# A change to a kernel

A Trainium2 kernel in raw Bass. Each change is traced through the code before it is run; then its result is given, and at the end why.

## The inputs

The reference program's inputs, by name, type and shape:

~~~text
x: float32 [64, 256, 512]
ctx_768: float32 [64, 256, 384]
L0_xattn_W_text: float32 [512, 512]
L0_xattn_b_text: float32 [512]
L0_xattn_W_audio: float32 [384, 512]
L0_xattn_b_audio: float32 [512]
L0_xattn_W_out: float32 [512, 512]
L0_xattn_b_out: float32 [512]
L0_xattn_g1: float32 [512]
L0_xattn_beta1: float32 [512]
L0_xattn_g2: float32 [512]
L0_xattn_beta2: float32 [512]
L0_xattn_g_out: float32 [512]
L0_xattn_beta_out: float32 [512]
~~~

## The kernel

This version passes the check below. Parts that the changes do not touch are left out, as marked.

~~~python
from contextlib import ExitStack
import numpy as np
import concourse.bass as bass
from concourse import mybir
F32 = mybir.dt.float32
F32R = mybir.dt.float32r
ALU = mybir.AluOpType
ACT = mybir.ActivationFunctionType
AX_X = mybir.AxisListType.X
P = 128
EPS = 1e-5
def cross_attention_kernel(nc, x_rows, xT, c_rows, cT, w_text, b_text, w_audio, b_audio, w_out, b_out,
                           g1, beta1, g2, beta2, g_out, beta_out, out):
    N, T, D = x_rows.shape[0], x_rows.shape[2], x_rows.shape[3]
    DC = c_rows.shape[3]
    H = w_text.shape[1]
    NB = 2
    LT = ST = T // NB
    L = S = LT * P
    DT, CT, HT = D // P, DC // P, H // P
    assert D == H == 4 * P and LT == ST == 2 and T == HT == DT and NB * L == 512 and N >= 6 and N % 2 == 0
    SCALE = float(1.0 / np.sqrt(np.float32(H)))
    with ExitStack() as stack:
        def sb(name, shape, dt=F32):
            return stack.enter_context(nc.sbuf_tensor(name, shape, dt))
        def bank(name):
            return stack.enter_context(nc.psum_tensor(name, [P, 512], F32))
        def sem(name):
            return stack.enter_context(nc.semaphore(name))
        ident = sb("ident", [P, P])
        neg_half, neg_one = sb("neg_half", [P, T]), sb("neg_one", [P, 1])
# ... lines 32 to 41 left out
        g1_col, beta1_col = sb("g1_col", [P, HT]), sb("beta1_col", [P, HT])
        g2_col, beta2_col = sb("g2_col", [P, HT]), sb("beta2_col", [P, HT])
        xT_in, cT_in = sb("xT_in", [P, DT, T * P]), sb("cT_in", [P, CT, T * P])
        c_kept = sb("c_kept", [P, T, DC])
        c_hi, c_lo = sb("c_hi", [P, T, DC], F32R), sb("c_lo", [P, T, DC], F32R)
        y_rows = [sb(f"y_rows{n}", [P, T, H]) for n in range(2)]
        xT_hi, xT_lo = sb("xT_hi", [P, DT, T * P], F32R), sb("xT_lo", [P, DT, T * P], F32R)
# ... lines 49 to 53 left out
        probs = sb("probs", [P, T, S])
        pT_hi, pT_lo = sb("pT_hi", [P, NB, ST * L], F32R), sb("pT_lo", [P, NB, ST * L], F32R)
        pcT_hi, pcT_lo = sb("pcT_hi", [P, CT, T * P], F32R), sb("pcT_lo", [P, CT, T * P], F32R)
        k_ssq, q_ssq = sb("k_ssq", [P, T]), sb("q_ssq", [P, T])
        k_ve, q_ve = sb("k_ve", [P, T]), sb("q_ve", [P, T])
        k_rs, q_rs = sb("k_rs", [P, T]), sb("q_rs", [P, T])
        y_bn, y_mv = sb("y_bn", [P, T, 6]), sb("y_mv", [P, T, 2])
        y_sc = sb("y_sc", [P, T, 3])
        row_max, neg_max = sb("row_max", [P, T]), sb("neg_max", [P, T])
        row_sum, row_inv = sb("row_sum", [P, T]), sb("row_inv", [P, T])
        wide = [bank(f"wide{t}") for t in range(T)]
        turn = [bank(f"turn{n}") for n in range(2)]
        score = [bank(f"score{b}") for b in range(NB)]
        wa_stage, wt_stage, wo_stage, waT_stage = k_cols, q_cols, y_rows[1], y_rows[0]
        wa_loaded, wo_loaded, wt_loaded = sem("wa_loaded"), sem("wo_loaded"), sem("wt_loaded")
        columns_loaded, rows_loaded = sem("columns_loaded"), sem("rows_loaded")
        x_loaded, c_loaded = sem("x_loaded"), sem("c_loaded")
        xT_loaded, cT_loaded = sem("xT_loaded"), sem("cT_loaded")
        stored = [sem(f"stored{t}") for t in range(T)]
        passed = sem("passed")
# ... lines 74 to 77 left out
        wt_hi_made, wt_split = sem("wt_hi_made"), sem("wt_split")
# ... lines 79 to 81 left out
        wao_done, wao_hi_made, wao_split = sem("wao_done"), sem("wao_hi_made"), sem("wao_split")
        bao_done, bao_made = sem("bao_done"), sem("bao_made")
        k_done, q_done, out_done = sem("k_done"), sem("q_done"), sem("out_done")
        k_sum_turned, q_sum_turned, pT_done = sem("k_sum_turned"), sem("q_sum_turned"), sem("pT_done")
        k_rs_spread, q_rs_spread = sem("k_rs_spread"), sem("q_rs_spread")
        score_done, pc_done = sem("score_done"), sem("pc_done")
        xT_hi_made, cT_hi_made = sem("xT_hi_made"), sem("cT_hi_made")
        k_centred, k_squared = sem("k_centred"), sem("k_squared")
        q_centred, q_squared, y_normed = sem("q_centred"), sem("q_squared"), sem("y_normed")
        kT_hi_made, qT_hi_made = sem("kT_hi_made"), sem("qT_hi_made")
        probs_made, pT_hi_made, pc_hi_made = sem("probs_made"), sem("pT_hi_made"), sem("pc_hi_made")
        xT_split, cT_split, pT_split, pc_split = sem("xT_split"), sem("cT_split"), sem("pT_split"), sem("pc_split")
        k_added, k_summed, k_ssq_made = sem("k_added"), sem("k_summed"), sem("k_ssq_made")
        q_added, q_summed, q_ssq_made = sem("q_added"), sem("q_summed"), sem("q_ssq_made")
        k_normed, q_normed = sem("k_normed"), sem("q_normed")
        kT_split, qT_split = sem("kT_split"), sem("qT_split")
        y_summed, y_stats, y_moments = sem("y_summed"), sem("y_stats"), sem("y_moments")
        max_made, neg_max_made, sums_inverted = sem("max_made"), sem("neg_max_made"), sem("sums_inverted")
        k_paired, q_paired = sem("k_paired"), sem("q_paired")
        k_var, q_var, y_var = sem("k_var"), sem("q_var"), sem("y_var")
        k_rstd, q_rstd, y_rstd = sem("k_rstd"), sem("q_rstd"), sem("y_rstd")
        y_scales = sem("y_scales")
        c_hi_made, c_split, x_biased = sem("c_hi_made"), sem("c_split"), sem("x_biased")
# ... lines 105 to 107 left out
        def wait(eng, semaphore, value):
            if not isinstance(value, int) or value > 0:
                eng.wait_ge(semaphore, value)
        def wait_apart(eng, semaphore, value):
            if not isinstance(value, int) or value > 0:
                eng.wait_ge(semaphore, value)
                eng.sem_inc(passed, 1)
# ... lines 115 to 124 left out
        def _(sp):
            def load_cT(i):
                sp.dma_start(cT_in[:], cT[i]).then_inc(cT_loaded, 16)
            def load_xT(i):
                sp.dma_start(xT_in[:], xT[i]).then_inc(xT_loaded, 16)
            def load_c(i):
                sp.dma_start(c_kept[:], c_rows[i]).then_inc(c_loaded, 16)
            def load_x(i, odd, t):
                sp.dma_start(y_rows[odd][:, t, :], x_rows[i, :, t, :]).then_inc(x_loaded, 16)
            sp.dma_start(wa_stage[:, 0:CT, :], w_audio.rearrange("(t p) h -> p t h", p=P)).then_inc(wa_loaded, 16)
            load_cT(0)
            columns = [(ba_col, b_audio), (bt_col, b_text), (g1_col, g1), (beta1_col, beta1),
# ... lines 137 to 146 left out
            def store_y(j, odd, t):
                wait_apart(sp, y_ready, T * j + t + 1)
                sp.dma_start(out[j, :, t, :], y_rows[odd][:, t, :]).then_inc(stored[t], 16)
            def step(i, odd, first=False, last=False):
                if not isinstance(i, int) or i >= 2:
                    store_y(i - 2, odd, 2)
                    store_y(i - 2, odd, 3)
                if not first:
                    wait_apart(sp, c_split, T * i)
                load_c(i)
                if not last:
                    wait_apart(sp, cT_split, CT * (i + 1))
                    load_cT(i + 1)
                if first:
                    wait_apart(sp, xT_split, DT)
                    load_xT(1)
                    sp.wait_ge(wao_done, CT)
                elif isinstance(i, int) and i == 1:
                    sp.wait_ge(bao_done, 1)
                for t in range(T):
                    if not isinstance(i, int) or i >= 2:
                        wait_apart(sp, stored[t], 16 * (i - 1))
                    load_x(i, odd, t)
                if not first and not last:
                    wait_apart(sp, xT_split, DT * (i + 1))
                    load_xT(i + 1)
                if not first:
                    store_y(i - 1, 1 - odd, 0)
                    store_y(i - 1, 1 - odd, 1)
            run_steps(sp, step)
            store_y(N - 2, 0, 2)
            store_y(N - 2, 0, 3)
            for t, by, count in ((0, 1, 1), (2, 1, 2), (1, 0, 1), (3, 1, 3)):
                sp.wait_ge(last_ready[by], count)
                sp.dma_start(out[N - 1, :, t, :], y_rows[1][:, t, :]).then_inc(stored[t], 16)
            for t in range(T):
                sp.wait_ge(stored[t], 16 * N)
        @block.tensor
        def _(pe):
# ... lines 186 to 194 left out
            def transposes(to, blocks):
                for m, b in enumerate(blocks):
                    done = nc.tensor.transpose(to[:, m * P:(m + 1) * P], b, ident[:])
                return done
# ... lines 199 to 205 left out
            def project_q(i, h):
                pe.wait_ge(k_centred, HT * i + h + 1)
                cols = slice(h * P, (h + 1) * P)
                terms = [(wt_hi[:, d, cols], wt_lo[:, d, cols], xT_hi[:, d, :], xT_lo[:, d, :]) for d in range(DT)]
                product(wide[h][:], terms, xT_split if h == 0 else None, DT * i).then_inc(q_done, 1)
            def turn_sum(i, to, summed, turned):
                pe.wait_ge(summed, i + 1)
                transposes(to, [square_sum[:, t * P:(t + 1) * P] for t in range(T)]).then_inc(turned, 1)
            def spread_rs(i, to, rs, rstd, spread):
                pe.wait_ge(rstd, i + 1)
                transposes(to, [rs[:, t:t + 1].broadcast_to([P, P]) for t in range(T)]).then_inc(spread, 1)
            def turn_p(j, b):
                pe.wait_ge(probs_made, T * j + LT * (b + 1))
                transposes(turn[b], [probs[:, LT * b + l, s * P:(s + 1) * P] for s in range(ST) for l in range(LT)]
                           ).then_inc(pT_done, 1)
            def scores(i, b, l):
                at = LT * b + l
# ... lines 223 to 250 left out
            def output(j, t):
                for d in range(CT):
                    output_part(j, t, d)
# ... lines 254 to 275 left out
            pe.wait_ge(wa_split, CT)
            def step(i, odd, first=False, last=False):
                j = i - 1
                project_k(i, 0)
                if not first:
                    turn_p(j, 0)
                project_k(i, 1)
                if not first:
                    turn_p(j, 1)
                project_k(i, 2)
                project_k(i, 3)
                if first:
                    pe.wait_ge(wt_split, DT)
                project_q(i, 0)
                if not first:
                    pe.wait_ge(pT_split, NB * j + 1)
                turn_sum(i, turn[0], k_summed, k_sum_turned)
                project_q(i, 1)
                spread_rs(i, turn[0], k_rs, k_rstd, k_rs_spread)
                project_q(i, 2)
                project_q(i, 3)
                if first:
                    fold_weights(0)
                else:
# ... lines 300 to 332 left out
            pe.wait_ge(q_centred, HT * N)
            output(N - 2, T - 1)
            turn_p(N - 1, 1)
            for b in range(NB):
                for d in range(CT):
                    if b == 0 and d == 2:
                        pe.wait_ge(pT_split, NB * (N - 1) + 1)
                    probs_context(N - 1, d, range(b, b + 1))
            for t in range(T):
                output(N - 1, t)
        @block.scalar
        def _(act):
            def xT_high(i, d):
                act.wait_ge(xT_loaded, 16 * (i + 1))
                wait(act, q_done, T * i)
                nc.scalar.copy(xT_hi[:, d, :], xT_in[:, d, :]).then_inc(xT_hi_made, 1)
            def cT_high(i, d):
                act.wait_ge(cT_loaded, 16 * (i + 1))
                wait(act, k_done, T * i)
                nc.scalar.copy(cT_hi[:, d, :], cT_in[:, d, :]).then_inc(cT_hi_made, 1)
            def pT_high(j, b):
                act.wait_ge(pT_done, NB * j + b + 1)
                wait(act, pc_done, CT * j)
                nc.scalar.copy(pT_hi[:, b, :], turn[b][:]).then_inc(pT_hi_made, 1)
            def pc_high(j, d):
                act.wait_ge(pc_done, CT * j + d + 1)
                wait(act, out_done, T * j)
                of = (score[0], score[1], turn[0])[d]
                nc.scalar.copy(pcT_hi[:, d, :], of[:]).then_inc(pc_hi_made, 1)
# ... lines 362 to 365 left out
            def k_centre(i, h):
                wait(act, kT_split, HT * (i - 1) + h + 1)
                wait(act, q_summed, i)
                centre(k_cols, h, bac_col, k_done, i, k_centred, k_squared)
            def q_centre(i, h):
                wait(act, qT_split, HT * (i - 1) + h + 1)
                act.wait_ge(k_summed, i + 1)
                centre(q_cols, h, btc_col, q_done, i, q_centred, q_squared)
            def k_high(i, h):
                act.wait_ge(k_normed, HT * i + h + 1)
                nc.scalar.activation(kT_hi[:, h, :], k_cols[:, h, :], ACT.Identity,
                                     bias=beta2_col[:, h:h + 1]).then_inc(kT_hi_made, 1)
            def q_high(i, h):
                act.wait_ge(q_normed, HT * i + h + 1)
                nc.scalar.activation(qT_hi[:, h, :], q_cols[:, h, :], ACT.Identity,
                                     bias=beta1_col[:, h:h + 1]).then_inc(qT_hi_made, 1)
            def y_norm(j, odd, t):
                act.wait_ge(y_scales, T * j + t + 1)
                nc.scalar.activation(y_rows[odd][:, t, :], y_rows[odd][:, t, :], ACT.Identity,
                                     scale=y_sc[:, t, 0:1], bias=y_sc[:, t, 1:2]).then_inc(y_normed, 1)
            def exponentials(i, b):
# ... lines 387 to 389 left out
                for l in range(LT):
                    at = LT * b + l
                    nc.scalar.activation(probs[:, at, :], score[b][:, l * S:(l + 1) * S], ACT.Exp,
                                         scale=SCALE, bias=neg_max[:, at:at + 1],
                                         accum_out=row_sum[:, at:at + 1]).then_inc(probs_made, 1)
            def wao_high(d):
                act.wait_ge(wao_done, d + 1)
                nc.scalar.copy(wao_hi[:, d, :], wide[d][:]).then_inc(wao_hi_made, 1)
# ... lines 398 to 411 left out
            waT_copy(3)
            act.wait_ge(wa_split, CT)
            act.wait_ge(b_centred, 2)
            def step(i, odd, first=False, last=False):
                j = i - 1
                if not first:
                    pT_high(j, 0)
                k_centre(i, 0)
                if not isinstance(i, int) or i >= 2:
                    y_norm(i - 2, odd, 2)
                if not first:
                    pT_high(j, 1)
                xT_high(i, 0)
                k_centre(i, 1)
                k_centre(i, 2)
                xT_high(i, 1)
                xT_high(i, 2)
                if not isinstance(i, int) or i >= 2:
                    y_norm(i - 2, odd, 3)
                xT_high(i, 3)
                k_centre(i, 3)
                if first:
                    act.wait_ge(wt_split, DT)
                q_centre(i, 0)
                q_centre(i, 1)
                k_high(i, 0)
                k_high(i, 1)
                q_centre(i, 2)
                k_high(i, 2)
                k_high(i, 3)
                q_centre(i, 3)
                if first:
                    wao_high(0)
                    wao_high(1)
                else:
                    for d in range(CT):
                        pc_high(j, d)
                for h in range(HT):
                    q_high(i, h)
                if first:
                    wao_high(2)
                if not last:
                    cT_high(i + 1, 0)
                    cT_high(i + 1, 1)
                    cT_high(i + 1, 2)
                if not first:
                    y_norm(j, 1 - odd, 0)
                exponentials(i, 0)
                if not first:
                    y_norm(j, 1 - odd, 1)
                exponentials(i, 1)
            run_steps(act, step)
            for b in range(NB):
                pT_high(N - 1, b)
            y_norm(N - 2, 0, 2)
            for d in range(CT):
                pc_high(N - 1, d)
            y_norm(N - 2, 0, 3)
# ... lines 470 to 472 left out
        def _(dve):
            def low(to, whole, hi):
                return nc.vector.tensor_tensor(to, whole, hi.bitcast(F32), ALU.subtract)
            def xT_low(i, d):
                dve.wait_ge(xT_hi_made, DT * i + d + 1)
                low(xT_lo[:, d, :], xT_in[:, d, :], xT_hi[:, d, :]).then_inc(xT_split, 1)
            def cT_low(i, d):
                dve.wait_ge(cT_hi_made, CT * i + d + 1)
                low(cT_lo[:, d, :], cT_in[:, d, :], cT_hi[:, d, :]).then_inc(cT_split, 1)
            def pT_low(j, b):
                dve.wait_ge(pT_hi_made, NB * j + b + 1)
                low(pT_lo[:, b, :], turn[b][:], pT_hi[:, b, :]).then_inc(pT_split, 1)
            def pc_low(j, d):
                dve.wait_ge(pc_hi_made, CT * j + d + 1)
                of = (score[0], score[1], turn[0])[d]
                low(pcT_lo[:, d, :], of[:], pcT_hi[:, d, :]).then_inc(pc_split, 1)
            def add_square(i, paired, squared, added):
                dve.wait_ge(paired, i + 1)
                dve.wait_ge(squared, HT * i + 3)
                nc.vector.tensor_tensor(squares[:, 2, :], squares[:, 0, :], squares[:, 2, :],
                                        ALU.add).then_inc(added, 1)
            def sum_squares(i, squared, added, summed, sum_turned, before):
                wait(dve, sum_turned, before)
                dve.wait_ge(added, i + 1)
                dve.wait_ge(squared, HT * (i + 1))
                nc.vector.tensor_tensor(square_sum[:], squares[:, 2, :], squares[:, 3, :],
                                        ALU.add).then_inc(summed, 1)
            def sum_rows(i, of, turned, ssq, made):
                dve.wait_ge(turned, i + 1)
                nc.vector.reduce_sum(ssq[:], of[:].rearrange("p (t f) -> p t f", t=T), AX_X).then_inc(made, 1)
# ... lines 503 to 513 left out
            def k_norm(i, h):
                norm(i, h, turn[0], k_cols, g2_col, k_centred, k_rs_spread, k_normed)
            def q_norm(i, h):
                norm(i, h, turn[1], q_cols, g1_col, q_centred, q_rs_spread, q_normed)
            def k_low(i, h):
                shifted_low(i, h, kT_lo, kT_hi, k_cols, beta2_col, kT_hi_made, kT_split)
# ... lines 520 to 528 left out
            def y_stat(j, odd, t):
                dve.wait_ge(y_summed, T * j + t + 1)
                nc.vector.bn_stats(y_bn[:, t, :], y_rows[odd][:, t, :]).then_inc(y_stats, 1)
            def y_moment(j, t):
                wait_apart(dve, y_stats, T * j + t + 1)
                nc.vector.bn_aggr(y_mv[:, t, :], y_bn[:, t, :]).then_inc(y_moments, 1)
            def maxima(i, b):
                tiles = slice(LT * b, LT * (b + 1))
                dve.wait_ge(score_done, NB * i + b + 1)
                nc.vector.reduce_max(row_max[:, tiles], score[b][:].rearrange("p (l s) -> p l s", l=LT),
                                     AX_X).then_inc(max_made, 1)
                dve.wait_ge(max_made, NB * i + b + 1)
                nc.vector.tensor_scalar(neg_max[:, tiles], row_max[:, tiles], -SCALE, None,
                                        ALU.mult).then_inc(neg_max_made, 1)
            def invert_sums(j):
                dve.wait_ge(probs_made, T * (j + 1))
                nc.vector.reciprocal(row_inv[:], row_sum[:]).then_inc(sums_inverted, 1)
            def finish_last(t):
                rows = y_rows[1][:, t, :]
                dve.wait_ge(y_normed, T * (N - 1) + t + 1)
                nc.vector.tensor_tensor(rows, rows, go_row[:], ALU.mult).then_inc(last_scaled[1], 1)
                dve.wait_ge(last_scaled[1], max(t, 1))
                nc.vector.tensor_tensor(rows, rows, betao_row[:], ALU.add).then_inc(last_ready[1], 1)
# ... lines 552 to 578 left out
            dve.wait_ge(b_mean_made, 1)
            for n, (to, of) in enumerate(((bac_col, ba_col), (btc_col, bt_col))):
                nc.vector.tensor_scalar(to[:], of[:], b_mean[:, n:n + 1], None, ALU.add).then_inc(b_centred, 1)
            dve.wait_ge(wt_loaded, 16)
            weights_means(wt_stage, DT, wt_mean, wt_summed, wt_mean_made)
            def step(i, odd, first=False, last=False):
                j = i - 1
                if not first:
                    invert_sums(j)
                    pT_low(j, 0)
                    pT_low(j, 1)
                xT_low(i, 0)
                if first:
                    for d in range(DT):
                        weights_low(wt_lo, wt_hi, wt_stage, d, wt_mean, wt_hi_made, wt_split)
                xT_low(i, 1)
                xT_low(i, 2)
                add_square(i, k_paired, k_squared, k_added)
                xT_low(i, 3)
                sum_squares(i, k_squared, k_added, k_summed, q_sum_turned, i)
                sum_rows(i, turn[0], k_sum_turned, k_ssq, k_ssq_made)
                k_norm(i, 0)
                k_norm(i, 1)
                k_low(i, 0)
                k_norm(i, 2)
                k_norm(i, 3)
                k_low(i, 1)
                add_square(i, q_paired, q_squared, q_added)
                k_low(i, 2)
                sum_squares(i, q_squared, q_added, q_summed, k_sum_turned, i + 1)
                k_low(i, 3)
                if not first:
                    pc_low(j, 0)
                sum_rows(i, turn[1], q_sum_turned, q_ssq, q_ssq_made)
                if not first:
                    pc_low(j, 1)
                    pc_low(j, 2)
# ... lines 616 to 631 left out
                    y_sum(j, 1 - odd, 1)
                if not last:
                    cT_low(i + 1, 0)
                if not first:
                    y_stat(j, 1 - odd, 0)
                    y_stat(j, 1 - odd, 1)
                    y_moment(j, 0)
                if not last:
                    cT_low(i + 1, 1)
                if not first:
                    y_moment(j, 1)
                    y_sum(j, 1 - odd, 2)
                    if not last:
                        y_sum(j, 1 - odd, 3)
                if not last:
                    cT_low(i + 1, 2)
                maxima(i, 0)
                maxima(i, 1)
                if not first:
                    y_stat(j, 1 - odd, 2)
                    if not last:
                        y_stat(j, 1 - odd, 3)
                    y_moment(j, 2)
                    if not last:
                        y_moment(j, 3)
            run_steps(dve, step)
# ... lines 658 to 673 left out
                finish_last(t)
        @block.gpsimd
        def _(pool):
            def scales(i, t, moments, mv, sc, var, rstd, made):
                at = T * i + t + 1
                wait_apart(pool, moments, at)
                nc.gpsimd.tensor_scalar(sc[:, t, 2:3], mv[:, t, 1:2], EPS, 1.0, ALU.add, ALU.mult).then_inc(var, 1)
                pool.wait_ge(var, at)
                nc.gpsimd.tensor_tensor(sc[:, t, 0:1], sc[:, t, 2:3], neg_half[:, 0:1], ALU.pow).then_inc(rstd, 1)
                wait_apart(pool, rstd, at)
                nc.gpsimd.tensor_scalar(sc[:, t, 1:2], mv[:, t, 0:1], sc[:, t, 0:1], neg_one[:, 0:1],
                                        ALU.mult, ALU.mult).then_inc(made, 1)
            def pair_squares(i, squared, paired):
                pool.wait_ge(squared, HT * i + 2)
                nc.gpsimd.tensor_tensor(squares[:, 0, :], squares[:, 0, :], squares[:, 1, :],
                                        ALU.add).then_inc(paired, 1)
            def row_rstd(i, ssq_made, ssq, ve, rs, var, rstd):
                wait_apart(pool, ssq_made, i + 1)
                nc.gpsimd.tensor_scalar(ve[:], ssq[:], 1.0 / H, EPS, ALU.mult, ALU.add).then_inc(var, 1)
                pool.wait_ge(var, i + 1)
                nc.gpsimd.tensor_tensor(rs[:], ve[:], neg_half[:], ALU.pow).then_inc(rstd, 1)
            def y_scale(j, t):
                scales(j, t, y_moments, y_mv, y_sc, y_var, y_rstd, y_scales)
            def split_c(i, t):
                if t == 0:
                    wait_apart(pool, c_loaded, 16 * (i + 1))
                    wait_apart(pool, pc_done, CT * i)
                nc.gpsimd.tensor_scalar(c_hi[:, t, :], c_kept[:, t, :], 1.0, 1.0, ALU.mult,
                                        ALU.mult).then_inc(c_hi_made, 1)
                pool.wait_ge(c_hi_made, T * i + t + 1)
                nc.gpsimd.tensor_tensor(c_lo[:, t, :], c_kept[:, t, :], c_hi[:, t, :].bitcast(F32),
                                        ALU.subtract).then_inc(c_split, 1)
            def bias_x(i, odd):
                wait_apart(pool, x_loaded, 16 * T * (i + 1))
                wait_apart(pool, x_biased, 16 * i)
                nc.gpsimd.dma_start(y_rows[odd][:], bao_row[:].rearrange("p (o h) -> p o h", o=1).broadcast_to([P, T, H]),
                                    accum_op=ALU.add).then_inc(x_biased, 16)
# ... lines 711 to 726 left out
            nc.gpsimd.affine_select(out=ident[:], in_=ident[:], compare_op=ALU.not_equal, fill=1.0, base=0,
                                    pattern=[[-1, P]], channel_multiplier=1).then_inc(ident_made, 1)
            nc.gpsimd.memset(ones[:], 1.0).then_inc(ident_made, 1)
            pool.wait_ge(wt_mean_made, 1)
            for d in range(DT):
                nc.gpsimd.tensor_scalar(wt_hi[:, d, :], wt_stage[:, d, :], wt_mean[:, d:d + 1], 1.0, ALU.add,
                                        ALU.mult).then_inc(wt_hi_made, 1)
            def step(i, odd, first=False, last=False):
                j = i - 1
                pair_squares(i, k_squared, k_paired)
                if not isinstance(i, int) or i >= 2:
                    finish_y(i - 2, odd, 2)
                    finish_y(i - 2, odd, 3)
                row_rstd(i, k_ssq_made, k_ssq, k_ve, k_rs, k_var, k_rstd)
                if not first:
                    bias_x(i, odd)
                pair_squares(i, q_squared, q_paired)
                row_rstd(i, q_ssq_made, q_ssq, q_ve, q_rs, q_var, q_rstd)
                if first:
                    pool.wait_ge(bao_made, 1)
                    pool.wait_ge(wao_done, CT)
                    bias_x(i, odd)
                for t in range(T):
                    split_c(i, t)
                if not first:
                    y_scale(j, 0)
                    y_scale(j, 1)
                    finish_y(j, 1 - odd, 0)
                    y_scale(j, 2)
                    y_scale(j, 3)
                    finish_y(j, 1 - odd, 1)
            run_steps(pool, step)
            for t in (2, 3):
                finish_y(N - 2, 0, t)
            for t in range(T):
                y_scale(N - 1, t)
            finish_last(1)
_INS = ["L0_xattn_W_text", "L0_xattn_b_text", "L0_xattn_W_audio", "L0_xattn_b_audio",
        "L0_xattn_W_out", "L0_xattn_b_out", "L0_xattn_g1", "L0_xattn_beta1", "L0_xattn_g2", "L0_xattn_beta2",
        "L0_xattn_g_out", "L0_xattn_beta_out"]
def kernel(**inputs):
# ... lines 768 to 773 left out
    B, L, D = x.shape
    DC = ctx.shape[2]
    N, TOK = B // 2, 2 * L
    T = TOK // P
# ... lines 778 to 784 left out
    for name, of in laid_out + [(name, inputs[name]) for name in _INS]:
        a = _np.ascontiguousarray(of)
        arrays[f"in_{name}"] = a
        args.append(nc.dram_tensor(f"in_{name}", a.shape, _mybir.dt.from_np(a.dtype), kind="ExternalInput").ap())
    out = nc.dram_tensor("out", arrays["in_x_rows"].shape, _mybir.dt.float32, kind="ExternalOutput").ap()
# ... lines 790 to 794 left out
~~~

## The check

Each version is built for the chip and then run in the instruction-level simulator with its race detector on. The run must end, and the outputs must be finite and agree with the reference within bounds. A version can fail by a data race, a semaphore race, a deadlock, NaN or inf, wrong values, a read of memory that it has not written, or a refusal by the build. The simulator fills memory that was never written with NaN and refuses most reads of bytes that still belong to an earlier tile. The race detector takes semaphore waits and drains, with what follows from them, as order. Queue order serves between TensorE's matmuls and transposes, except in the row-tile case below; on another engine it does not order a compute instruction's write after an earlier compute instruction's read, whatever the distance. It also counts as data races, when nothing orders them, two engines on one PSUM bank and 32-partition quadrant, reads included; two matmuls from different row tiles of one tiling mode into one bank and quadrant; and two Pool instructions in which different Q7 cores both read or both write the same 16 partitions, the cores being counted from each operand's start partition. A wait on an engine's compute instruction covers its earlier compute instructions. Most reads of SBUF or PSUM bytes last written under another tensor's name are refused, padding included.

## Change 1, to the kernel above

~~~diff
--- before.py
+++ after.py
@@ -59,7 +59,7 @@
         k_rs, q_rs = sb("k_rs", [P, T]), sb("q_rs", [P, T])
         y_bn, y_mv = sb("y_bn", [P, T, 6]), sb("y_mv", [P, T, 2])
         y_sc = sb("y_sc", [P, T, 3])
-        row_max, neg_max = sb("row_max", [P, T]), sb("neg_max", [P, T])
+        neg_max = sb("neg_max", [P, T])
         row_sum, row_inv = sb("row_sum", [P, T]), sb("row_inv", [P, T])
         wide = [bank(f"wide{t}") for t in range(T)]
         turn = [bank(f"turn{n}") for n in range(2)]
@@ -86,6 +86,7 @@
         k_rs_spread, q_rs_spread = sem("k_rs_spread"), sem("q_rs_spread")
         score_done, pc_done = sem("score_done"), sem("pc_done")
         xT_hi_made, cT_hi_made = sem("xT_hi_made"), sem("cT_hi_made")
+        xT_negated = sem("xT_negated")
         k_centred, k_squared = sem("k_centred"), sem("k_squared")
         q_centred, q_squared, y_normed = sem("q_centred"), sem("q_squared"), sem("y_normed")
         kT_hi_made, qT_hi_made = sem("kT_hi_made"), sem("qT_hi_made")
@@ -96,7 +97,7 @@
         k_normed, q_normed = sem("k_normed"), sem("q_normed")
         kT_split, qT_split = sem("kT_split"), sem("qT_split")
         y_summed, y_stats, y_moments = sem("y_summed"), sem("y_stats"), sem("y_moments")
-        max_made, neg_max_made, sums_inverted = sem("max_made"), sem("neg_max_made"), sem("sums_inverted")
+        q_scaled, neg_max_made, sums_inverted = sem("q_scaled"), sem("neg_max_made"), sem("sums_inverted")
         k_paired, q_paired = sem("k_paired"), sem("q_paired")
         k_var, q_var, y_var = sem("k_var"), sem("q_var"), sem("y_var")
         k_rstd, q_rstd, y_rstd = sem("k_rstd"), sem("q_rstd"), sem("y_rstd")
@@ -147,35 +148,30 @@
             def store_y(j, odd, t):
                 wait_apart(sp, y_ready, T * j + t + 1)
                 sp.dma_start(out[j, :, t, :], y_rows[odd][:, t, :]).then_inc(stored[t], 16)
+            load_c(0)
             def step(i, odd, first=False, last=False):
-                if not isinstance(i, int) or i >= 2:
-                    store_y(i - 2, odd, 2)
-                    store_y(i - 2, odd, 3)
-                if not first:
-                    wait_apart(sp, c_split, T * i)
-                load_c(i)
                 if not last:
                     wait_apart(sp, cT_split, CT * (i + 1))
                     load_cT(i + 1)
-                if first:
-                    wait_apart(sp, xT_split, DT)
-                    load_xT(1)
+                    wait_apart(sp, xT_hi_made, i + 1)
+                    load_xT(i + 1)
+                if first:
                     sp.wait_ge(wao_done, CT)
                 elif isinstance(i, int) and i == 1:
                     sp.wait_ge(bao_done, 1)
+                else:
+                    for t in range(T):
+                        store_y(i - 2, odd, t)
                 for t in range(T):
                     if not isinstance(i, int) or i >= 2:
                         wait_apart(sp, stored[t], 16 * (i - 1))
                     load_x(i, odd, t)
-                if not first and not last:
-                    wait_apart(sp, xT_split, DT * (i + 1))
-                    load_xT(i + 1)
-                if not first:
-                    store_y(i - 1, 1 - odd, 0)
-                    store_y(i - 1, 1 - odd, 1)
+                if not last:
+                    wait_apart(sp, c_split, T * (i + 1))
+                    load_c(i + 1)
             run_steps(sp, step)
-            store_y(N - 2, 0, 2)
-            store_y(N - 2, 0, 3)
+            for t in range(T):
+                store_y(N - 2, 0, t)
             for t, by, count in ((0, 1, 1), (2, 1, 2), (1, 0, 1), (3, 1, 3)):
                 sp.wait_ge(last_ready[by], count)
                 sp.dma_start(out[N - 1, :, t, :], y_rows[1][:, t, :]).then_inc(stored[t], 16)
@@ -207,7 +203,9 @@
                 pe.wait_ge(k_centred, HT * i + h + 1)
                 cols = slice(h * P, (h + 1) * P)
                 terms = [(wt_hi[:, d, cols], wt_lo[:, d, cols], xT_hi[:, d, :], xT_lo[:, d, :]) for d in range(DT)]
-                product(wide[h][:], terms, xT_split if h == 0 else None, DT * i).then_inc(q_done, 1)
+                if h == 0:
+                    pe.wait_ge(xT_split, 16 * (i + 1))
+                product(wide[h][:], terms).then_inc(q_done, 1)
             def turn_sum(i, to, summed, turned):
                 pe.wait_ge(summed, i + 1)
                 transposes(to, [square_sum[:, t * P:(t + 1) * P] for t in range(T)]).then_inc(turned, 1)
@@ -216,7 +214,7 @@
                 transposes(to, [rs[:, t:t + 1].broadcast_to([P, P]) for t in range(T)]).then_inc(spread, 1)
             def turn_p(j, b):
                 pe.wait_ge(probs_made, T * j + LT * (b + 1))
-                transposes(turn[b], [probs[:, LT * b + l, s * P:(s + 1) * P] for s in range(ST) for l in range(LT)]
+                transposes(score[b], [probs[:, LT * b + l, s * P:(s + 1) * P] for s in range(ST) for l in range(LT)]
                            ).then_inc(pT_done, 1)
             def scores(i, b, l):
                 at = LT * b + l
@@ -276,23 +274,19 @@
             pe.wait_ge(wa_split, CT)
             def step(i, odd, first=False, last=False):
                 j = i - 1
-                project_k(i, 0)
-                if not first:
-                    turn_p(j, 0)
-                project_k(i, 1)
-                if not first:
-                    turn_p(j, 1)
-                project_k(i, 2)
-                project_k(i, 3)
+                for h in range(HT):
+                    project_k(i, h)
                 if first:
                     pe.wait_ge(wt_split, DT)
                 project_q(i, 0)
-                if not first:
-                    pe.wait_ge(pT_split, NB * j + 1)
                 turn_sum(i, turn[0], k_summed, k_sum_turned)
                 project_q(i, 1)
                 spread_rs(i, turn[0], k_rs, k_rstd, k_rs_spread)
+                if not first:
+                    turn_p(j, 0)
                 project_q(i, 2)
+                if not first:
+                    turn_p(j, 1)
                 project_q(i, 3)
                 if first:
                     fold_weights(0)
@@ -342,10 +336,17 @@
                 output(N - 1, t)
         @block.scalar
         def _(act):
-            def xT_high(i, d):
+            def xT_high(i):
                 act.wait_ge(xT_loaded, 16 * (i + 1))
                 wait(act, q_done, T * i)
-                nc.scalar.copy(xT_hi[:, d, :], xT_in[:, d, :]).then_inc(xT_hi_made, 1)
+                nc.scalar.copy(xT_hi[:], xT_in[:]).then_inc(xT_hi_made, 1)
+            def xT_minus(i):
+                act.wait_ge(xT_hi_made, i + 1)
+                nc.scalar.mul(xT_lo[:], xT_hi[:].bitcast(F32), -1.0).then_inc(xT_negated, 1)
+            def c_high(i):
+                act.wait_ge(c_loaded, 16 * (i + 1))
+                wait(act, pc_done, CT * i)
+                nc.scalar.copy(c_hi[:], c_kept[:]).then_inc(c_hi_made, 1)
             def cT_high(i, d):
                 act.wait_ge(cT_loaded, 16 * (i + 1))
                 wait(act, k_done, T * i)
@@ -353,7 +354,7 @@
             def pT_high(j, b):
                 act.wait_ge(pT_done, NB * j + b + 1)
                 wait(act, pc_done, CT * j)
-                nc.scalar.copy(pT_hi[:, b, :], turn[b][:]).then_inc(pT_hi_made, 1)
+                nc.scalar.copy(pT_hi[:, b, :], score[b][:]).then_inc(pT_hi_made, 1)
             def pc_high(j, d):
                 act.wait_ge(pc_done, CT * j + d + 1)
                 wait(act, out_done, T * j)
@@ -390,7 +391,7 @@
                 for l in range(LT):
                     at = LT * b + l
                     nc.scalar.activation(probs[:, at, :], score[b][:, l * S:(l + 1) * S], ACT.Exp,
-                                         scale=SCALE, bias=neg_max[:, at:at + 1],
+                                         bias=neg_max[:, at:at + 1],
                                          accum_out=row_sum[:, at:at + 1]).then_inc(probs_made, 1)
             def wao_high(d):
                 act.wait_ge(wao_done, d + 1)
@@ -412,32 +413,31 @@
             waT_copy(3)
             act.wait_ge(wa_split, CT)
             act.wait_ge(b_centred, 2)
+            act.wait_ge(q_scaled, 2)
             def step(i, odd, first=False, last=False):
                 j = i - 1
-                if not first:
-                    pT_high(j, 0)
+                late = not isinstance(i, int) or i >= 2
+                if first:
+                    xT_high(0)
+                    xT_minus(0)
                 k_centre(i, 0)
-                if not isinstance(i, int) or i >= 2:
-                    y_norm(i - 2, odd, 2)
-                if not first:
-                    pT_high(j, 1)
-                xT_high(i, 0)
+                if not first:
+                    exponentials(j, 1)
                 k_centre(i, 1)
                 k_centre(i, 2)
-                xT_high(i, 1)
-                xT_high(i, 2)
-                if not isinstance(i, int) or i >= 2:
-                    y_norm(i - 2, odd, 3)
-                xT_high(i, 3)
                 k_centre(i, 3)
-                if first:
-                    act.wait_ge(wt_split, DT)
                 q_centre(i, 0)
+                if late:
+                    y_norm(i - 2, odd, 0)
                 q_centre(i, 1)
+                if not first:
+                    pT_high(j, 0)
                 k_high(i, 0)
                 k_high(i, 1)
+                k_high(i, 2)
+                if not first:
+                    pT_high(j, 1)
                 q_centre(i, 2)
-                k_high(i, 2)
                 k_high(i, 3)
                 q_centre(i, 3)
                 if first:
@@ -446,23 +446,34 @@
                 else:
                     for d in range(CT):
                         pc_high(j, d)
-                for h in range(HT):
-                    q_high(i, h)
+                if late:
+                    y_norm(i - 2, odd, 1)
+                if not last:
+                    xT_high(i + 1)
+                q_high(i, 0)
+                q_high(i, 1)
+                if not last:
+                    xT_minus(i + 1)
+                q_high(i, 2)
+                q_high(i, 3)
                 if first:
                     wao_high(2)
+                c_high(i)
+                if late:
+                    y_norm(i - 2, odd, 2)
                 if not last:
                     cT_high(i + 1, 0)
                     cT_high(i + 1, 1)
                     cT_high(i + 1, 2)
-                if not first:
-                    y_norm(j, 1 - odd, 0)
+                if late:
+                    y_norm(i - 2, odd, 3)
                 exponentials(i, 0)
-                if not first:
-                    y_norm(j, 1 - odd, 1)
-                exponentials(i, 1)
             run_steps(act, step)
+            exponentials(N - 1, 1)
             for b in range(NB):
                 pT_high(N - 1, b)
+            y_norm(N - 2, 0, 0)
+            y_norm(N - 2, 0, 1)
             y_norm(N - 2, 0, 2)
             for d in range(CT):
                 pc_high(N - 1, d)
@@ -473,15 +484,12 @@
         def _(dve):
             def low(to, whole, hi):
                 return nc.vector.tensor_tensor(to, whole, hi.bitcast(F32), ALU.subtract)
-            def xT_low(i, d):
-                dve.wait_ge(xT_hi_made, DT * i + d + 1)
-                low(xT_lo[:, d, :], xT_in[:, d, :], xT_hi[:, d, :]).then_inc(xT_split, 1)
             def cT_low(i, d):
                 dve.wait_ge(cT_hi_made, CT * i + d + 1)
                 low(cT_lo[:, d, :], cT_in[:, d, :], cT_hi[:, d, :]).then_inc(cT_split, 1)
             def pT_low(j, b):
                 dve.wait_ge(pT_hi_made, NB * j + b + 1)
-                low(pT_lo[:, b, :], turn[b][:], pT_hi[:, b, :]).then_inc(pT_split, 1)
+                low(pT_lo[:, b, :], score[b][:], pT_hi[:, b, :]).then_inc(pT_split, 1)
             def pc_low(j, d):
                 dve.wait_ge(pc_hi_made, CT * j + d + 1)
                 of = (score[0], score[1], turn[0])[d]
@@ -535,11 +543,8 @@
             def maxima(i, b):
                 tiles = slice(LT * b, LT * (b + 1))
                 dve.wait_ge(score_done, NB * i + b + 1)
-                nc.vector.reduce_max(row_max[:, tiles], score[b][:].rearrange("p (l s) -> p l s", l=LT),
-                                     AX_X).then_inc(max_made, 1)
-                dve.wait_ge(max_made, NB * i + b + 1)
-                nc.vector.tensor_scalar(neg_max[:, tiles], row_max[:, tiles], -SCALE, None,
-                                        ALU.mult).then_inc(neg_max_made, 1)
+                nc.vector.reduce_max(neg_max[:, tiles], score[b][:].rearrange("p (l s) -> p l s", l=LT),
+                                     AX_X, negate=True).then_inc(neg_max_made, 1)
             def invert_sums(j):
                 dve.wait_ge(probs_made, T * (j + 1))
                 nc.vector.reciprocal(row_inv[:], row_sum[:]).then_inc(sums_inverted, 1)
@@ -579,36 +584,36 @@
             dve.wait_ge(b_mean_made, 1)
             for n, (to, of) in enumerate(((bac_col, ba_col), (btc_col, bt_col))):
                 nc.vector.tensor_scalar(to[:], of[:], b_mean[:, n:n + 1], None, ALU.add).then_inc(b_centred, 1)
+            for of in (g1_col, beta1_col):
+                nc.vector.tensor_scalar(of[:], of[:], SCALE, None, ALU.mult).then_inc(q_scaled, 1)
             dve.wait_ge(wt_loaded, 16)
             weights_means(wt_stage, DT, wt_mean, wt_summed, wt_mean_made)
             def step(i, odd, first=False, last=False):
                 j = i - 1
-                if not first:
-                    invert_sums(j)
-                    pT_low(j, 0)
-                    pT_low(j, 1)
-                xT_low(i, 0)
                 if first:
                     for d in range(DT):
                         weights_low(wt_lo, wt_hi, wt_stage, d, wt_mean, wt_hi_made, wt_split)
-                xT_low(i, 1)
-                xT_low(i, 2)
+                if not first:
+                    invert_sums(j)
                 add_square(i, k_paired, k_squared, k_added)
-                xT_low(i, 3)
                 sum_squares(i, k_squared, k_added, k_summed, q_sum_turned, i)
                 sum_rows(i, turn[0], k_sum_turned, k_ssq, k_ssq_made)
                 k_norm(i, 0)
                 k_norm(i, 1)
+                if not first:
+                    pT_low(j, 0)
+                k_norm(i, 2)
                 k_low(i, 0)
-                k_norm(i, 2)
                 k_norm(i, 3)
+                if not first:
+                    pT_low(j, 1)
                 k_low(i, 1)
+                k_low(i, 2)
                 add_square(i, q_paired, q_squared, q_added)
-                k_low(i, 2)
                 sum_squares(i, q_squared, q_added, q_summed, k_sum_turned, i + 1)
+                if not first:
+                    pc_low(j, 0)
                 k_low(i, 3)
-                if not first:
-                    pc_low(j, 0)
                 sum_rows(i, turn[1], q_sum_turned, q_ssq, q_ssq_made)
                 if not first:
                     pc_low(j, 1)
@@ -632,25 +637,23 @@
                     y_sum(j, 1 - odd, 1)
                 if not last:
                     cT_low(i + 1, 0)
+                    cT_low(i + 1, 1)
+                maxima(i, 0)
+                if not last:
+                    cT_low(i + 1, 2)
+                if not first:
+                    y_sum(j, 1 - odd, 2)
+                maxima(i, 1)
+                if not first and not last:
+                    y_sum(j, 1 - odd, 3)
                 if not first:
                     y_stat(j, 1 - odd, 0)
                     y_stat(j, 1 - odd, 1)
-                    y_moment(j, 0)
-                if not last:
-                    cT_low(i + 1, 1)
-                if not first:
-                    y_moment(j, 1)
-                    y_sum(j, 1 - odd, 2)
-                    if not last:
-                        y_sum(j, 1 - odd, 3)
-                if not last:
-                    cT_low(i + 1, 2)
-                maxima(i, 0)
-                maxima(i, 1)
-                if not first:
                     y_stat(j, 1 - odd, 2)
                     if not last:
                         y_stat(j, 1 - odd, 3)
+                    y_moment(j, 0)
+                    y_moment(j, 1)
                     y_moment(j, 2)
                     if not last:
                         y_moment(j, 3)
@@ -674,15 +677,19 @@
                 finish_last(t)
         @block.gpsimd
         def _(pool):
-            def scales(i, t, moments, mv, sc, var, rstd, made):
-                at = T * i + t + 1
-                wait_apart(pool, moments, at)
-                nc.gpsimd.tensor_scalar(sc[:, t, 2:3], mv[:, t, 1:2], EPS, 1.0, ALU.add, ALU.mult).then_inc(var, 1)
-                pool.wait_ge(var, at)
-                nc.gpsimd.tensor_tensor(sc[:, t, 0:1], sc[:, t, 2:3], neg_half[:, 0:1], ALU.pow).then_inc(rstd, 1)
-                wait_apart(pool, rstd, at)
-                nc.gpsimd.tensor_scalar(sc[:, t, 1:2], mv[:, t, 0:1], sc[:, t, 0:1], neg_one[:, 0:1],
-                                        ALU.mult, ALU.mult).then_inc(made, 1)
+            def scales(j, t):
+                at = T * j + t + 2
+                both = slice(t, t + 2)
+                wait_apart(pool, y_moments, at)
+                nc.gpsimd.tensor_scalar(y_sc[:, both, 2:3], y_mv[:, both, 1:2], EPS, 1.0, ALU.add,
+                                        ALU.mult).then_inc(y_var, 2)
+                pool.wait_ge(y_var, at)
+                nc.gpsimd.tensor_tensor(y_sc[:, both, 0:1], y_sc[:, both, 2:3], neg_half[:, 0:2].rearrange("p (t o) -> p t o", o=1),
+                                        ALU.pow).then_inc(y_rstd, 2)
+                wait_apart(pool, y_rstd, at)
+                for n in (t, t + 1):
+                    nc.gpsimd.tensor_scalar(y_sc[:, n, 1:2], y_mv[:, n, 0:1], y_sc[:, n, 0:1], neg_one[:, 0:1],
+                                            ALU.mult, ALU.mult).then_inc(y_scales, 1)
             def pair_squares(i, squared, paired):
                 pool.wait_ge(squared, HT * i + 2)
                 nc.gpsimd.tensor_tensor(squares[:, 0, :], squares[:, 0, :], squares[:, 1, :],
@@ -692,15 +699,12 @@
                 nc.gpsimd.tensor_scalar(ve[:], ssq[:], 1.0 / H, EPS, ALU.mult, ALU.add).then_inc(var, 1)
                 pool.wait_ge(var, i + 1)
                 nc.gpsimd.tensor_tensor(rs[:], ve[:], neg_half[:], ALU.pow).then_inc(rstd, 1)
-            def y_scale(j, t):
-                scales(j, t, y_moments, y_mv, y_sc, y_var, y_rstd, y_scales)
+            def add_xT(i):
+                wait_apart(pool, xT_negated, i + 1)
+                nc.gpsimd.dma_start(xT_lo[:], xT[i], accum_op=ALU.add).then_inc(xT_split, 16)
             def split_c(i, t):
                 if t == 0:
-                    wait_apart(pool, c_loaded, 16 * (i + 1))
-                    wait_apart(pool, pc_done, CT * i)
-                nc.gpsimd.tensor_scalar(c_hi[:, t, :], c_kept[:, t, :], 1.0, 1.0, ALU.mult,
-                                        ALU.mult).then_inc(c_hi_made, 1)
-                pool.wait_ge(c_hi_made, T * i + t + 1)
+                    pool.wait_ge(c_hi_made, i + 1)
                 nc.gpsimd.tensor_tensor(c_lo[:, t, :], c_kept[:, t, :], c_hi[:, t, :].bitcast(F32),
                                         ALU.subtract).then_inc(c_split, 1)
             def bias_x(i, odd):
@@ -727,39 +731,45 @@
             nc.gpsimd.affine_select(out=ident[:], in_=ident[:], compare_op=ALU.not_equal, fill=1.0, base=0,
                                     pattern=[[-1, P]], channel_multiplier=1).then_inc(ident_made, 1)
             nc.gpsimd.memset(ones[:], 1.0).then_inc(ident_made, 1)
+            add_xT(0)
             pool.wait_ge(wt_mean_made, 1)
             for d in range(DT):
                 nc.gpsimd.tensor_scalar(wt_hi[:, d, :], wt_stage[:, d, :], wt_mean[:, d:d + 1], 1.0, ALU.add,
                                         ALU.mult).then_inc(wt_hi_made, 1)
             def step(i, odd, first=False, last=False):
                 j = i - 1
+                late = not isinstance(i, int) or i >= 2
                 pair_squares(i, k_squared, k_paired)
-                if not isinstance(i, int) or i >= 2:
+                if late:
+                    scales(i - 2, 0)
+                row_rstd(i, k_ssq_made, k_ssq, k_ve, k_rs, k_var, k_rstd)
+                if late:
+                    scales(i - 2, 2)
+                pair_squares(i, q_squared, q_paired)
+                if not first:
+                    bias_x(j, 1 - odd)
+                if late:
+                    finish_y(i - 2, odd, 0)
+                row_rstd(i, q_ssq_made, q_ssq, q_ve, q_rs, q_var, q_rstd)
+                if late:
+                    finish_y(i - 2, odd, 1)
+                if not last:
+                    add_xT(i + 1)
+                for t in range(T):
+                    split_c(i, t)
+                if late:
                     finish_y(i - 2, odd, 2)
                     finish_y(i - 2, odd, 3)
-                row_rstd(i, k_ssq_made, k_ssq, k_ve, k_rs, k_var, k_rstd)
-                if not first:
-                    bias_x(i, odd)
-                pair_squares(i, q_squared, q_paired)
-                row_rstd(i, q_ssq_made, q_ssq, q_ve, q_rs, q_var, q_rstd)
                 if first:
                     pool.wait_ge(bao_made, 1)
-                    pool.wait_ge(wao_done, CT)
-                    bias_x(i, odd)
-                for t in range(T):
-                    split_c(i, t)
-                if not first:
-                    y_scale(j, 0)
-                    y_scale(j, 1)
-                    finish_y(j, 1 - odd, 0)
-                    y_scale(j, 2)
-                    y_scale(j, 3)
-                    finish_y(j, 1 - odd, 1)
             run_steps(pool, step)
-            for t in (2, 3):
+            scales(N - 2, 0)
+            scales(N - 2, 2)
+            for t in range(T):
                 finish_y(N - 2, 0, t)
-            for t in range(T):
-                y_scale(N - 1, t)
+            bias_x(N - 1, 1)
+            scales(N - 1, 0)
+            scales(N - 1, 2)
             finish_last(1)
 _INS = ["L0_xattn_W_text", "L0_xattn_b_text", "L0_xattn_W_audio", "L0_xattn_b_audio",
         "L0_xattn_W_out", "L0_xattn_b_out", "L0_xattn_g1", "L0_xattn_beta1", "L0_xattn_g2", "L0_xattn_beta2",
~~~

### Trace

**Step 1. Hunks in order.**
1. `row_max` goes; `neg_max` stays.
2. New semaphores `xT_negated` and `q_scaled`; `max_made` goes.
3. SP: `load_c(0)` before the steps; `load_xT(i+1)` waits on `xT_hi_made`; stores of item i-2 are grouped in step i; `load_c(i+1)` closes the step. The early wait on `c_split` and the stores of i-1 go.
4. PE: `project_q` waits `xT_split` in sixteens; `turn_p` writes `score[b]` instead of `turn[b]`; the printed `pT_split` wait in the step goes.
5. ACT: whole-tile `xT_high`, new `xT_minus` and `c_high`; `pT_high` reads `score[b]`; Exp loses SCALE; order changes, with `exponentials(j, 1)` moved to the next step.
6. DVE: `xT_low` goes; `pT_low` reads `score[b]`; `reduce_max` is negated; g1 and beta1 are scaled; order changes.
7. Pool: paired `scales`, accumulating DMA `add_xT`, c_hi no longer made here, `bias_x` moved from step i to step i+1.

**Step 2. Scaling.** g1_col and beta1_col are multiplied by SCALE, so q carries it and scores come out scaled. Exp uses scale 1 and the bias is the negated maximum: consistent. The DVE reads these columns in `q_norm` only after `q_centred`. ACT produces that after `act.wait_ge(q_scaled, 2)`, so the write is ordered before the read.

**Step 3. xT path.** `xT_high(i+1)` waits `q_done` at 4(i+1), so every read of xT_hi and xT_lo for item i has ended. `xT_minus` waits `xT_hi_made` i+2; `add_xT` waits `xT_negated` i+2; PE waits `xT_split` 16(i+2). Only one such DMA is in flight, because the next one follows `q_done`. xT_in is read only by `xT_high` now, and `load_xT(i+1)` waits `xT_hi_made` i+1. Accumulate and cast are both permitted on Pool's software descriptor path, as the Trainium skill's DMA page states. Does `add_xT(0)` in Pool's prologue block `wt_hi`? ACT reaches `xT_minus(0)` after `wa_split`, `b_centred` and `q_scaled`, which the DVE raises before its `wt` work. No cycle shows in the printed lines.

**Step 4. c path.** `load_c(0)`, then `c_high(0)` at `c_loaded` 16, then `split_c(0,t)`, then `c_split` 4, then `load_c(1)`. c_hi overwrites wait `pc_done` 3i. c_lo is written after `c_hi_made` i+1, which follows that wait. This is sound.

**Step 5. Paired scales.** `scales(i-2, 0)` waits `y_moments` 4(i-2)+2, and y_var and y_rstd each rise by 2. Operands [P,2,1] match. Could DVE's `y_moment(i-1)` overwrite y_mv while Pool still reads it? In step i DVE first passes q_rs_spread, which follows `row_rstd` on Pool after both `scales` calls; a wait on an engine's compute instruction covers its earlier compute instructions. Both are ordered.

**Step 6. Step cycle.** ACT: `q_centre(i,1)`, `pT_high(j,0)`, k_high 0 to 2, `pT_high(j,1)`, `q_centre(i,2)`. PE: `project_q` 1, spread, `turn_p` 0, `project_q` 2, `turn_p` 1. DVE: k_norm 0 and 1, `pT_low` 0, k_norm 2, `k_low` 0, k_norm 3, `pT_low` 1. `k_high(i,2)` needs k_norm 2, which needs `pT_low` 0, which needs `pT_high` 0, already earlier on ACT. No loop is found.

**Step 7. y_rows and x_loaded.** The wait is `wait_apart(pool, x_loaded, 16 * T * (i + 1))`; four loads add 64 per item. Can loads of item i+1 be issued before those of item i have landed and been waited for?

Steady case, i=2: `load_x(2)` follows `store_y(0, 0, t)`, which waits `y_ready`, raised by `finish_y(0, ...)`. On Pool in step 2 `finish_y(i-2, odd, 0)` comes after `bias_x(1, 1)`, whose wait on `x_loaded` 128 has passed. So item 1's loads have landed. The same chain holds for a middle trip and for N-1.

First trips: SP step 0 issues `load_x(0, 0, t)` for four t, then waits `c_split` 4 and issues `load_c(1)`. SP step 1 waits `cT_split` 6, `xT_hi_made` 2 and `bao_done` 1, then issues `load_x(1, 1, t)`. The branch `elif isinstance(i, int) and i == 1` has no store, and the wait on `stored[t]` needs i >= 2.

Who has waited on x_loaded by then? Before the change Pool's `bias_x(0)` stood in step 0 ahead of `split_c(0,t)`, and SP waited `c_split` 4 at the start of step 1, so x_loaded 64 was proven. Now `bias_x(0, 0)` sits in Pool's step 1 as `bias_x(j, 1 - odd)`. In step 0 `split_c(0, t)` waits only `c_hi_made`. `xT_hi_made` 2, `cT_split` 6 and `bao_done` concern other buffers.

So up to eight loads, worth 128, are outstanding on `x_loaded` when Pool waits for 64. The Trainium skill's DMA page says two DMAs in flight on one semaphore can fill each other's count, and that completion is not FIFO per issuing engine. The wait can be met with increments of `load_x(1)`. Then the accumulate into `y_rows[0]` is also unordered with `load_x(0)`.

**Step 8. score banks as transpose targets.** `turn_p(j,b)` waits `probs_made`, so Exp has left the bank. In the epilogue `probs_context(N-1, d, range(b, b+1))` runs b outer, and `pc_high` shows that d=1 goes to `score[1]`. After `turn_p(N-1, 1)` fills `score[1]`, d=1 with b=0 would write it, while the only printed wait is `pT_split` NB*(N-1)+1, at d==2. `pT_high(N-1,1)` and `pT_low(N-1,1)` still read `score[1]` and need +2. The waits inside `probs_context` and lines 300 to 332 are left out, so this is a strong suspicion of a data race late in the run, not closed by printed lines.

**Step 9. Weighing.** Step 7 rests on printed lines, apart from left-out prologue parts that would hardly wait on `x_loaded`. It is met at item 1, near the start. Step 8 lies at the end and partly on unseen waits. The forecast is a semaphore race on `x_loaded` at Pool's `bias_x(0)`, with a data race as the next candidate.

Verdict before the run: it fails with a semaphore race (chance of passing: 6 in 100).

### Result

The version failed with a semaphore race.

~~~text
SemaphoreRace: Pool (I-3713) waits for semaphore $105 x_loaded >= 64, which can be met by SP (I-74) (incremented it to 16), SP (I-75) (incremented it to 32), SP (I-76) (incremented it to 48), SP (I-77) (incremented it to 64) and also by SP (I-88) (incremented it to 80), SP (I-89) (incremented it to 96), SP (I-90) (incremented it to 112), SP (I-91) (incremented it to 128): on hardware the wait may pass after either.
~~~

## Trying a fix

Step 7 found it: Pool's `x_loaded >= 64` is `bias_x(0, 0)`; SP I-74 to I-77 are item 0's loads, I-88 to I-91 item 1's. SP must see 64 before issuing the latter. Step 8's unguarded `score[1]` is mended also, with `pT_split` at `NB * N`.

~~~diff
--- before.py
+++ after.py
@@ -159,4 +159,5 @@
                     sp.wait_ge(wao_done, CT)
                 elif isinstance(i, int) and i == 1:
+                    sp.wait_ge(x_loaded, 16 * T)
                     sp.wait_ge(bao_done, 1)
                 else:
@@ -330,6 +331,6 @@
             for b in range(NB):
                 for d in range(CT):
-                    if b == 0 and d == 2:
-                        pe.wait_ge(pT_split, NB * (N - 1) + 1)
+                    if b == 0 and d == 1:
+                        pe.wait_ge(pT_split, NB * N)
                     probs_context(N - 1, d, range(b, b + 1))
             for t in range(T):
~~~

Item 1's increments now follow the four that Pool counts, and item 0's loads need nothing from Pool, so no cycle arises. From item 2 on, `store_y` carries the order. The `pT_split` wait comes after `turn_p(N - 1, 1)`, and `pc_low` cannot precede it, since `pc_done` needs b = 1. The left-out DVE epilogue remains a risk: paired `scales(N - 2, 2)` needs `y_moments` for tile 3 before ACT's `pc_high`. Chance of passing: 72 in 100.

The patched version passed the check.

The run confirms the cause: the message is gone with item 1's loads behind SP's wait. The patch cures the race, though it was not run on a chip, and gives up those loads' overlap with item 0's. "item 0's loads need nothing from Pool" is false: the `wao_done` wait before them likely depends, through `fold_weights(0)`, whose definition is left out, on Pool's `k_rstd`. The `pT_split` hunk and `pc_done` claim guess at `probs_context`; no run tested that hunk alone.

## Why change 1 failed

The rule that decides the case is the race detector's, and the Trainium skill's DMA page agrees: two in-flight DMAs sharing a semaphore can fill each other's count. For such DMAs, later increments are harmless only when ordered after the wait, or after the increments which that wait counted.

In the passing kernel `bias_x(0, 0)` stood ahead of `split_c`, and SP's step 1 waited `wait_apart(sp, c_split, T * i)` before loading.

A chip could be harmed: the accumulate may start before item 0's rows land and lose a write.

The trace in hindsight. Step 7 decided it, and it holds: it compared what SP's step 1 waits for with what `split_c` now waits for. Its steady case relies on `finish_y` raising `y_ready`; the calls of `finish_y` are printed, but its definition is left out.

Step 2 is false in "The DVE reads these columns in `q_norm`": `q_norm` takes `g1_col`, while `beta1_col` is read by ACT in `q_high`. ACT's `act.wait_ge(q_scaled, 2)` orders that read.

Step 8 rests partly on the left-out `probs_context`, and no run settles it: the patched version mended both places at once, so the old order was never run without the first race. Step 9's remark on the left-out prologue is a guess.

To carry over. When a wait on a DMA semaphore moves to a later step, check what else made the issuer hold back its next loads on that semaphore, the first trips above all, where guarded stores and waits are skipped.
